# A change to a kernel

A Trainium2 kernel in raw Bass. Each change is traced through the code before it is run; then its result is given, and at the end why.

## The kernel

This version passes the check below. Parts that the changes do not touch are left out, as marked.

~~~python
from contextlib import ExitStack
import concourse.bass as bass
from concourse import mybir
F32 = mybir.dt.float32
F32R = mybir.dt.float32r
I32 = mybir.dt.int32
ALU = mybir.AluOpType
ACT = mybir.ActivationFunctionType
AX = mybir.AxisListType.X
P = 128
NEG = -1e30
SLOPE = 0.2
EPS = 1e-5
def at_least(eng, sem, value):
    if not isinstance(value, int) or value > 0:
        eng.wait_ge(sem, value)
def pause(eng, sem, value, own):
    if not isinstance(value, int) or value > 0:
        eng.wait_ge(sem, value)
        eng.sem_inc(own, 1)
class Steps:
    def __init__(self, eng, sem, per):
        self.eng, self.sem, self.per, self.base, self.k = eng, sem, per, 0, 0
    def unit(self, n):
        assert self.k in (0, self.per), self.k
        self.base, self.k = n * self.per, 0
    def done(self, instruction):
        self.k += 1
        instruction.then_inc(self.sem, 1)
    def wait(self):
        self.eng.wait_ge(self.sem, self.base + self.k)
def graph_net(nc, x, adj, w_proj, w_att, b_att, attn_w, attn_b, w1, b1, w2, b2, g1, beta1, g2, beta2, out):
    B, N, D = x.shape
    H, K2 = w_att.shape
    HK = K2 // 2
    L, _, F = w1.shape
    NT = B * N // P
    GPT = P // N
    KD = D // P
    CF = F // P
    TG = 4
    NG = NT // TG
    TOK = TG * P
    QG = 4
    LAPS = NG // QG
    SLOTS = L * QG
    WC = D + 2 * H
    HC = HK + 1
    RING = 2
# ... lines 50 to 54 left out
    def row(ap, n):
        return ap.rearrange("(a n) -> a n", a=1).broadcast_to([P, n])
    ctx = ExitStack()
    with ctx:
        def sb(name, shape, dt=F32, where=None):
            return (where or ctx).enter_context(nc.sbuf_tensor(name, shape, dt))
        def sem(name):
            return ctx.enter_context(nc.semaphore(name))
        bank = [ctx.enter_context(nc.psum_tensor(f"bank{i}", [P, 512], F32)) for i in range(8)]
        ident = sb("ident", [P, P])
        node_of = sb("node_of", [P, N])
        same_graph = sb("same_graph", [P, P])
        minus_half = sb("minus_half", [P, TG])
        w1_hi, w1_lo = (sb(n, [P, L, KD, F], F32R) for n in ("w1_hi", "w1_lo"))
        w2_hi, w2_lo = (sb(n, [P, L, CF, D], F32R) for n in ("w2_hi", "w2_lo"))
        b1_col = sb("b1_col", [P, L, CF])
        g1_row = sb("g1_row", [P, L, D])
# ... lines 72 to 74 left out
        with first:
# ... lines 76 to 124 left out
            HEAD, LAG = 16, 10
# ... lines 126 to 148 left out
            def _(sp):
# ... lines 150 to 159 left out
                with nc.allow_non_contiguous_dma(reason="small columns, broadcast rows"):
                    for k in range(KD):
                        sp.dma_start(wcat[:, k, 0:D], w_proj[k * P:(k + 1) * P, :]).then_inc(s_cat, 16)
                    for i in range(2):
                        sp.dma_start(watt_row[:, i], w_att[:, i * HK:(i + 1) * HK].rearrange("(a h) k -> a h k", a=1)
                                     .broadcast_to([P, H, HK])).then_inc(s_cat, 16)
# ... lines 166 to 186 left out
            def _(pe):
                def step(tau, t):
                    if isinstance(tau, int) and tau < 2 * L:
# ... lines 190 to 193 left out
                        for c in range(half * CF // 2, (half + 1) * CF // 2):
                            for k in range(KD):
                                mm = pe.matmul(bank[7][:, H * HC + l * CF + c:H * HC + l * CF + c + 1],
                                               raw[:, l, k * F + c * P:k * F + (c + 1) * P], beta1_col[:, l, k:k + 1],
                                               start=(k == 0), stop=(k == KD - 1))
                        mm.then_inc(s_bias, 1)
# ... lines 200 to 208 left out
                    if has(T):
# ... lines 210 to 213 left out
                        for k in range(KD):
                            mm = pe.transpose(bank[r % 2][:, k * P:(k + 1) * P], hrelu[:, r % 2, k * P:(k + 1) * P], ident[:])
                        mm.then_inc(q_tr, 1)
                    T, r = tau - 8, (t - 8)
                    if has(T):
# ... lines 219 to 223 left out
                        for h in range(H):
                            mm = pe.matmul(bank[7][:, h * HC:(h + 1) * HC], weights_T[:, r % 2, h, :],
                                           xh[:, r % 4, h, :], start=True, stop=True)
                        mm.then_inc(q_ag, 1)
                    T, r = tau - 7, (t - 7)
                    if has(T):
                        pe.wait_ge(q_e, 2 * T + 2)
                        at_least(pe, q_ev, 2 * T)
                        for h in range(H):
                            mm = pe.transpose(bank[5 + h // 4][:, (h % 4) * P:(h % 4 + 1) * P], weights[:, h, :], ident[:])
                        mm.then_inc(q_wt, 1)
                    T, r = tau - 3, (t - 3)
                    if has(T):
# ... lines 237 to 242 left out
                        for k in range(KD):
                            for p, (a, w) in enumerate(((hT_hi, wcat_hi), (hT_hi, wcat_lo), (hT_lo, wcat_hi))):
                                mm = pe.matmul(bank[2 + r % 2][:, 0:WC], a[:, r % 2, k * P:(k + 1) * P], w[:, k, :],
# ... lines 246 to 249 left out
            def _(act):
# ... lines 251 to 256 left out
                def step(tau, t):
# ... lines 258 to 274 left out
                    if has(T):
                        act.wait_ge(q_nmr, T + 1)
                        at_least(act, q_tr, T - 1)
                        act.activation(hrelu[:, r % 2, :], xin[:, T % XR, :], ACT.Relu,
                                       bias=nmr[:, r % 4, 0:1], scale=rstd[:, r % 4, 0:1]).then_inc(q_h, 1)
# ... lines 280 to 287 left out
                    if has(T):
                        act.wait_ge(q_wt, T + 1)
                        at_least(act, q_ag, T - 1)
                        for b in range(2):
                            act.copy(weights_T[:, r % 2, 4 * b:4 * b + 4, :].rearrange("p h i -> p (h i)"),
                                     bank[5 + b][:]).then_inc(q_ev, 1)
                    T, r = tau - 10, (t - 10)
                    if has(T):
# ... lines 296 to 298 left out
                        act.activation(x_act[:, T % 8, :],
                                       x_res[:, T % 8, :], ACT.Relu,
                                       bias=nmr[:, (r + 1) % 4, 1:2], scale=rstd[:, (r + 1) % 4, 1:2]).then_inc(q_act, 1)
# ... lines 302 to 310 left out
                    if isinstance(tau, int) and tau == HEAD - 1:
                        act.wait_ge(s_w2, 16 * L)
                        act.sem_inc(s_ready, 1)
                steps(act, step)
            @blk.gpsimd
            def _(pool):
                pool.memset(ident[:], 0.0).then_inc(s_fill, 1)
                pool.memset(node_of[:], 0.0).then_inc(s_fill, 1)
                pool.memset(minus_half[:], -0.5).then_inc(s_const, 1)
# ... lines 320 to 328 left out
                def step(tau, t):
                    S, r = tau - 1, (t - 1)
                    if counted(S):
                        pool.wait_ge(q_mv, S + 1)
                        at_least(pool, q_act, S - 12)
                        pool.tensor_tensor(rstd[:, r % 4, :], vare[:, r % 4, :], minus_half[:, 0:2], ALU.pow).then_inc(q_rs, 1)
                    T, r = tau - 6, (t - 6)
                    if has(T):
                        pool.wait_ge(q_msk, T + 1)
                        at_least(pool, q_d, T)
                        pool.tensor_tensor(scored[:], masked[:], a_src[:, r % 4, :].unsqueeze(2).broadcast_to([P, H, N]),
                                           ALU.add).then_inc(q_sc, 1)
# ... lines 341 to 350 left out
                    if has(T):
                        pool.wait_ge(q_asd, 2 * T + 2)
                        at_least(pool, q_bc, T - 1)
                        pool.tensor_tensor(dst_diag[:, r % 2], node_of[:].unsqueeze(1).broadcast_to([P, H, N]),
                                           a_dst[:, r % 4, :].unsqueeze(2).broadcast_to([P, H, N]), ALU.mult).then_inc(q_diag, 1)
                    T, r = tau - 8, (t - 8)
                    if has(T):
# ... lines 358 to 360 left out
                        pool.tensor_tensor(x_res[:, T % 8, :], headout[:], xin[:, T % XR, :], ALU.add).then_inc(q_res, 1)
# ... lines 362 to 365 left out
            def _(dve):
# ... lines 367 to 370 left out
                dve.wait_ge(s_cat, 16 * (KD + 2))
                done = 0
                for k in range(KD):
                    for i in range(2):
                        if done:
                            dve.wait_ge(s_su, done)
                        dve.tensor_tensor(prod[:], wcat[:, k, 0:D].rearrange("p (h k) -> p h k", h=H), watt_row[:, i],
                                          ALU.mult).then_inc(s_su, 1)
                        dve.wait_ge(s_su, done + 1)
                        dve.tensor_reduce(wcat[:, k, D + i * H:D + (i + 1) * H], prod[:], AX, ALU.add).then_inc(s_su, 1)
# ... lines 381 to 387 left out
                score = Steps(dve, q_vs, 4)
                heads = Steps(dve, q_vh, 2)
                def step(tau, t):
                    scores = tau - 6
                    if has(scores):
                        dve.wait_ge(q_ne, scores + 1)
                        dve.wait_ge(q_bc, scores + 1)
                        at_least(dve, q_sc, scores)
                        dve.tensor_tensor(masked[:], bank[4][:].rearrange("p (h j) -> p h j", h=H),
                                          no_edge[:].unsqueeze(1).broadcast_to([P, H, N]), ALU.add).then_inc(q_msk, 1)
                    S, s = tau - 1, (t - 1)
                    if counted(S):
                        dve.wait_ge(q_mean, S + 1)
                        dve.tensor_scalar(vare[:, s % 4].unsqueeze(2), mv[:, s % 4, :, 1:2], EPS, None, ALU.add).then_inc(q_mv, 1)
                    if has(tau):
                        if t % 4 == 0:
                            pause(dve, q_ld, 32 * (tau // 4 + 1), q_own)
                        dve.bn_stats(stats[:, 0, :], xin[:, tau % XR, :]).then_inc(q_s0, 1)
                    if has(scores):
                        score.unit(scores)
                        dve.wait_ge(q_msk, scores + 1)
# ... lines 409 to 415 left out
                    if isinstance(tau, int) and tau == 2 * L:
                        dve.wait_ge(s_bias, 2 * L)
                        dve.tensor_tensor(b1_col[:].rearrange("p l c -> p (l c)"), bank[7][:, H * HC:H * HC + L * CF],
                                          b1_raw[:].rearrange("p l c -> p (l c)"), ALU.add).then_inc(s_b1, 1)
# ... lines 420 to 425 left out
                    if has(scores):
                        score.wait()
                        score.done(dve.tensor_tensor(top_s[:], top[:], a_src[:, (t - 6) % 4, :], ALU.add))
                    if counted(S):
                        dve.wait_ge(q_rs, S + 1)
                        dve.scalar_tensor_tensor(nmr[:, s % 4].unsqueeze(2), mv[:, s % 4, :, 0:1], -1.0,
                                                 rstd[:, s % 4].unsqueeze(2), ALU.mult, ALU.mult).then_inc(q_nmr, 1)
                    if has(tau - 9):
                        pause(dve, q_res, tau - 8, q_own)
                        dve.bn_stats(stats[:, 1, :], x_res[:, (tau - 9) % 8, :]).then_inc(q_s1, 1)
                    if has(T):
                        heads.wait()
# ... lines 438 to 441 left out
                    if has(tau):
                        pause(dve, q_s0, tau + 1, q_own)
                        last = dve.bn_aggr(mv[:, t % 4, 0, :], stats[:, 0, :])
                    if has(tau - 9):
                        pause(dve, q_s1, tau - 8, q_own)
                        last = dve.bn_aggr(mv[:, t % 4, 1, :], stats[:, 1, :])
                    if counted(tau):
                        last.then_inc(q_mean, 1)
                    T = tau - 5
                    if has(T):
                        dve.tensor_scalar(no_edge[:], adjin[:, T % XR, :], 0.0, NEG, ALU.is_le, ALU.mult).then_inc(q_ne, 1)
                    if has(scores):
                        score.wait()
                        score.done(dve.scalar_tensor_tensor(top_l[:], top_s[:], SLOPE, top_s[:], ALU.mult, ALU.max))
                        dve.wait_ge(q_sc, scores + 1)
                        score.done(dve.scalar_tensor_tensor(leaky[:], scored[:], SLOPE, scored[:], ALU.mult, ALU.max))
                    T, r = tau - 4, (t - 4)
                    if has(T):
# ... lines 460 to 465 left out
                        dve.tensor_tensor(a_src[:, r % 4, :], X[:, D:D + H], batt_row[:], ALU.add).then_inc(q_asd, 1)
                        dve.tensor_copy(a_dst[:, r % 4, :], X[:, D + H:D + 2 * H]).then_inc(q_asd, 1)
                    if has(scores):
                        score.wait()
                        at_least(dve, q_e, 2 * scores)
                        dve.tensor_tensor(shifted[:], leaky[:], top_l[:].unsqueeze(2).broadcast_to([P, H, N]),
                                          ALU.subtract).then_inc(q_d, 1)
                    if splits_w1(tau):
                        part = tau - FIRST_PART
                        l, q = part // 4, part % 4
                        high, low = (w[:, l].rearrange("p c f -> p (c f)")[:, q * W1P:(q + 1) * W1P] for w in (w1_hi, w1_lo))
                        dve.wait_ge(s_whi, part + 1)
                        dve.scalar_tensor_tensor(low, raw[:, l, q * W1P:(q + 1) * W1P], g1_col[:, l, q // 2:q // 2 + 1],
                                                 high.bitcast(F32), ALU.mult, ALU.subtract).then_inc(s_wlo, 1)
                steps(dve, step)
        second = ExitStack()
        with second:
            c1_row, g2_row, beta2_row = (sb(n, [P, L, D], where=second) for n in ("c1_row", "g2_row", "beta2_row"))
            x_cur = sb("x_cur", [P, QG, TG, D], where=second)
            x_fin = sb("x_fin", [P, 2, TG, D], where=second)
            adj_raw = sb("adj_raw", [P, QG, TG, N], I32, where=second)
            mask = sb("mask", [P, QG, TG, N], where=second)
            mask_sum = sb("mask_sum", [P, TG, N], where=second)
            dots = sb("dots", [P, D], where=second)
            s_src, s_dst = (sb(n, [P, TG], where=second) for n in ("s_src", "s_dst"))
            src_b = sb("src_b", [P, TG], where=second)
            diag2 = sb("diag2", [P, TG, N], where=second)
            masked2, scored2, leaky2, shifted2 = (sb(n, [P, TG, N], where=second)
                                                  for n in ("masked2", "scored2", "leaky2", "shifted2"))
            top2, top2_s, top2_l = (sb(n, [P, TG], where=second) for n in ("top2", "top2_s", "top2_l"))
# ... lines 496 to 521 stand in the diff
            s_atT, s_atk, s_agg = sem("attn_T_ready"), sem("attn_T_kept"), sem("aggregated")
            s_inv, s_u, s_sta, s_mva = sem("row_sums"), sem("residual_a"), sem("a_stats"), sem("a_mean_var")
            s_rsa, s_nma, s_n = sem("a_rstd"), sem("a_shift"), sem("n_ready")
            s_nT, s_nhi, s_nlo, s_base = sem("nT"), sem("nT_hi_ready"), sem("nT_lo_ready"), sem("base_ready")
            s_b, s_g2, s_c1 = sem("bias_rows_loaded"), sem("g2_rows_loaded"), sem("c1_row_made")
            b2_row = y_tok[:, 0, 0:L, :]
            blk = second.enter_context(nc.Block())
            def slots(eng, before, some, after):
                before()
                some(0, range(1), False)
                with eng.Fori(0, LAPS - 1) as i:
                    some(i, range(1, SLOTS + 1), False)
                some(LAPS - 1, range(1, SLOTS), True)
# ... lines 535 to 540 stand in the diff
                    n = lap * QG + g
                    sp.dma_start(x_cur[:, g], act_d[:, bass.ts(n, TG), :]).then_inc(s_in[g], 16)
                    sp.dma_start(adj_raw[:, g], adj_v[:, bass.ts(n, TG), :]).then_inc(s_in[g], 16)
                def load_res(lap, g):
                    n = lap * QG + g
                    sp.dma_start(x_fin[:, g % 2], res_d[:, bass.ts(n, TG), :]).then_inc(s_res[g % 2], 16)
                def before():
                    load(0, 0)
                    with nc.allow_non_contiguous_dma(reason="broadcast rows"):
                        for dst, src, done in ((c1_row[:], beta1, s_b), (b2_row, b2, s_b),
                                               (g2_row[:], g2, s_g2), (beta2_row[:], beta2, s_g2)):
                            sp.dma_start(dst.rearrange("p l d -> p (l d)"),
                                         row(src.rearrange("l d -> (l d)"), L * D)).then_inc(done, 16)
# ... lines 554 to 557 left out
                def refill(i, g, last):
                    if not last:
                        pause(sp, s_u, TG * (i * SLOTS + (L - 1) * QG + g + 1), s_own_sp)
                        load(i + 1, g)
                def put_out(i, g, last):
# ... lines 563 to 568 left out
                    elif not last:
                        load_res(i + 1, g - 2)
                def lap(i, last):
                    for g in range(3):
                        refill(i, g, last)
                    put_out(i, 0, last)
                    refill(i, 3, last)
                    for g in range(1, QG):
                        put_out(i, g, last)
                before()
                with sp.Fori(0, LAPS - 1) as i:
                    lap(i, False)
# ... lines 581 to 589 stand in the diff
                    pe.wait_ge(s_at, GPT * (V + 1))
                    for t in range(TG):
                        mm = pe.transpose(ATT_T[:, t * P:(t + 1) * P], attn[:, t, :], ident[:])
                    mm.then_inc(s_atT, 1)
                def aggregate(V, s):
                    l, g = layer_group(s)
                    pe.wait_ge(s_atk, V + 1)
                    for t in range(TG):
                        mm = pe.matmul(AGG[t // 2][:, (t % 2) * D:(t % 2 + 1) * D], attn_T[:, t, :], x_cur[:, g, t, :],
                                       start=True, stop=True)
                    mm.then_inc(s_agg, 1)
                def turn_n(V, s):
                    for k in range(KD):
# ... lines 603 to 628 stand in the diff
                def before():
                    spread(0, 0)
                    turn_attn(0, 0)
                    aggregate(0, 0)
                    spread(1, 1)
                    turn_n(0, 0)
# ... lines 635 to 665 stand in the diff
                        act.activation(y_tok[:, par, t, :], y_tok[:, par, t, :], ACT.Identity, bias=nm_f[:, t:t + 1],
                                       scale=rs_f[:, t:t + 1]).then_inc(s_yn, 1)
                def exp(V, s):
                    act.wait_ge(s_sh, V + 1)
                    at_least(act, s_atT, V)
                    for g in range(GPT):
                        act.activation(attn[g * N:(g + 1) * N, :, g * N:(g + 1) * N],
                                       shifted2[g * N:(g + 1) * N], ACT.Exp).then_inc(s_at, 1)
                def keep_attn(V, s):
                    act.wait_ge(s_atT, V + 1)
                    at_least(act, s_agg, V)
                    act.copy(attn_T[:].rearrange("p t i -> p (t i)"), ATT_T[:]).then_inc(s_atk, 1)
# ... lines 678 to 684 stand in the diff
                        act.wait_ge(s_nT, KD * V + k + 1)
                        act.copy(nT_hi[:, s % 2, k, :], NT_B[k][:]).then_inc(s_nhi, 1)
                def before():
                    act.wait_ge(s_zero, 1)
                    exp(0, 0)
                    keep_attn(0, 0)
                    norm_n(0, 0)
                    split_n(0, 0)
                    exp(1, 1)
# ... lines 694 to 709 stand in the diff
                def after(U):
                    norm_y(U, (SLOTS - 1) % 2, range(TG))
                slots(act, before, some, after)
            @blk.gpsimd
# ... lines 714 to 731 stand in the diff
                        pool.wait_ge(s_x, 2 * U + 6)
                        pool.wait_ge(s_res[g % 2], 16 * (i * (QG // 2) + g // 2 + 1))
                        pool.tensor_tensor(x_fin[:, g % 2], x_fin[:, g % 2], y, ALU.add).then_inc(s_fin, 1)
# ... lines 735 to 782 stand in the diff
                        dve.wait_ge(s_fin, i * QG + s + 1 - (L - 1) * QG)
# ... lines 784 to 804 stand in the diff
                    if ts[0] == 0:
                        if l == 0:
                            dve.wait_ge(s_in[g], 32 * (i + s // SLOTS + 1))
                        else:
                            dve.wait_ge(s_x, 2 * (V - QG) + 6)
                    for t in ts:
                        for j, dst in enumerate((s_src, s_dst)):
                            n = 2 * t + j
                            at_least(dve, s_dots, 8 * V + n)
                            dve.tensor_tensor_reduce(dots[:], x_cur[:, g, t, :], att_row[:, l, j, :], 1.0, 0.0,
                                                     ALU.mult, ALU.add, dst[:, t:t + 1]).then_inc(s_dots, 1)
                def diagonal(i, s):
                    l, g = layer_group(s)
                    V = i * SLOTS + s
                    dve.wait_ge(s_dots, 2 * TG * (V + 1))
                    at_least(dve, s_spread, V)
                    dve.tensor_tensor(diag2[:], node_of[:].unsqueeze(1).broadcast_to([P, TG, N]),
                                      s_dst[:].unsqueeze(2).broadcast_to([P, TG, N]), ALU.mult).then_inc(s_dg, 1)
                    score.unit(V)
                    score.done(dve.tensor_scalar(src_b[:], s_src[:], attb_row[:, l:l + 1], None, ALU.add))
                    if l == 0:
                        score.done(dve.tensor_tensor(mask_sum[:], adj_raw[:, g], node_of[:].unsqueeze(1).broadcast_to([P, TG, N]),
                                                     ALU.add))
                        score.wait()
                        score.done(dve.tensor_scalar(mask[:, g], mask_sum[:], 0.0, NEG, ALU.is_le, ALU.mult))
                        score.wait()
                    else:
                        score.k += 2
                        dve.sem_inc(s_sc, 2)
                def scores(i, s):
                    l, g = layer_group(s)
                    V = i * SLOTS + s
                    score.wait()
                    dve.wait_ge(s_spread, V + 1)
                    score.done(dve.tensor_tensor(masked2[:], SPREAD[:, 0:TG * N].rearrange("p (t j) -> p t j", t=TG), mask[:, g],
                                                 ALU.add))
                    score.wait()
                    score.done(dve.tensor_reduce(top2[:], masked2[:], AX, ALU.max))
                    dve.tensor_tensor(scored2[:], masked2[:], src_b[:].unsqueeze(2).broadcast_to([P, TG, N]),
                                      ALU.add).then_inc(s_scd, 1)
                    score.wait()
                    score.done(dve.tensor_tensor(top2_s[:], top2[:], src_b[:], ALU.add))
                    dve.wait_ge(s_scd, 2 * V + 1)
                    dve.scalar_tensor_tensor(leaky2[:], scored2[:], SLOPE, scored2[:], ALU.mult, ALU.max).then_inc(s_scd, 1)
                    score.wait()
                    score.done(dve.scalar_tensor_tensor(top2_l[:], top2_s[:], SLOPE, top2_s[:], ALU.mult, ALU.max))
                    score.wait()
                    dve.wait_ge(s_scd, 2 * V + 2)
# ... lines 853 to 861 stand in the diff
                    l, g = layer_group(s)
# ... lines 863 to 940 stand in the diff
_OUTS = [((128, 64, 256), 'float32')]
def kernel(**inputs):
    import numpy as _np
    import concourse.bacc as _bacc
    from concourse import mybir as _mybir
# ... lines 946 to 959 left out
~~~

## The check

Each version is built for the chip and then run in the instruction-level simulator with its race detector on. The run must end, and the outputs must be finite and agree with the reference within bounds. A version can fail by a data race, a semaphore race, a deadlock, NaN or inf, wrong values, a read of memory that it has not written, or a refusal by the build. The simulator fills memory that was never written with NaN and refuses most reads of bytes that still belong to an earlier tile.

## Change 1, to the kernel above

~~~diff
--- before.py
+++ after.py
@@ -496,26 +496,27 @@
             attn = sb("attn", [P, TG, P], where=second)
             attn_T = sb("attn_T", [P, TG, P], where=second)
             row_sum, row_inv = (sb(n, [P, TG], where=second) for n in ("row_sum", "row_inv"))
-            n_tok = sb("n_tok", [P, TG, D], where=second)
+            n_tok = sb("n_tok", [P, 2, TG, D], where=second)
             nT_hi, nT_lo = (sb(n, [P, 2, KD, TOK], F32R, where=second) for n in ("nT_hi", "nT_lo"))
-            base = sb("base", [P, 2, TG, D], where=second)
-            hid = sb("hid", [P, RING, TOK], where=second)
-            hid_hi, hid_lo = (sb(n, [P, RING, TOK], F32R, where=second) for n in ("hid_hi", "hid_lo"))
+            HRING = 3
+            hid_hi, hid_lo = (sb(n, [P, HRING, TOK], F32R, where=second) for n in ("hid_hi", "hid_lo"))
             y_tok = sb("y_tok", [P, 2, TG, D], where=second)
             st_a, st_f = (sb(n, [P, TG, 6], where=second) for n in ("st_a", "st_f"))
             mv_a, mv_f = (sb(n, [P, TG, 2], where=second) for n in ("mv_a", "mv_f"))
-            ve_a, ve_f, rs_a, rs_f, nm_a, nm_f = (sb(n, [P, TG], where=second)
-                                                  for n in ("ve_a", "ve_f", "rs_a", "rs_f", "nm_a", "nm_f"))
-            HID, FF = (bank[0], bank[1]), (bank[2], bank[3])
-            SPREAD, ATT_T = bank[4], bank[5]
+            ve_a, ve_f, ng_a, ng_f = (sb(n, [P, TG], where=second) for n in ("ve_a", "ve_f", "ng_a", "ng_f"))
+            rs_a, rs_f, nm_a, nm_f = (sb(n, [P, TG], where=second) for n in ("rs_a", "rs_f", "nm_a", "nm_f"))
+            HID, FF = (bank[0], bank[1], bank[4]), (bank[2], bank[3])
+            SPREAD = ATT_T = bank[5]
             AGG = NT_B = (bank[6], bank[7])
+            LAG = 2
             s_in = [sem(f"group_loaded{g}") for g in range(QG)]
             s_res = [sem(f"res_loaded{i}") for i in range(2)]
             s_out = [sem(f"group_stored{i}") for i in range(2)]
             s_own, s_own_sp, s_zero, s_scd = sem("vector_paused"), sem("sync_paused"), sem("attn_zeroed"), sem("scores_leaky")
-            s_hid, s_gelu, s_split, s_ff = sem("hidden"), sem("gelu"), sem("hidden_split"), sem("ff_chunk")
+            s_hid, s_gelu, s_hi, s_split, s_ff = sem("hidden"), sem("gelu"), sem("hidden_hi"), sem("hidden_split"), sem("ff_chunk")
             s_y = sem("ff_read")
             s_stf, s_mvf, s_rsf, s_nmf, s_yn = sem("y_stats"), sem("y_mean_var"), sem("y_rstd"), sem("y_shift"), sem("y_norm")
+            s_vef, s_vea = sem("y_var_eps"), sem("a_var_eps")
             s_x, s_fin = sem("x_new"), sem("out_ready")
             s_dots, s_dg = sem("dots_done"), sem("dst_diagonal")
             s_spread, s_sc, s_sh, s_at = sem("dst_spread"), sem("score_steps"), sem("shifted_ready"), sem("attn_ready")
@@ -535,6 +536,8 @@
                 after((LAPS - 1) * SLOTS + SLOTS - 1)
             def layer_group(s):
                 return s % SLOTS // QG, s % QG
+            def ahead(s, last):
+                return [not last or s + n < SLOTS for n in (1, 2, 3)]
             @blk.sync
             def _(sp):
                 def load(lap, g):
@@ -581,9 +584,9 @@
                 lap(LAPS - 1, True)
             @blk.tensor
             def _(pe):
-                pe.sem_inc(s_ff, RING)
                 def spread(V, s):
                     pe.wait_ge(s_dg, V + 1)
+                    at_least(pe, s_atk, V)
                     pe.matmul(SPREAD[:, 0:TG * N], same_graph[:], diag2[:].rearrange("p t j -> p (t j)"),
                               start=True, stop=True).then_inc(s_spread, 1)
                 def turn_attn(V, s):
@@ -603,26 +606,27 @@
                         if k == 0:
                             pe.wait_ge(s_n, TG * (V + 1))
                         for t in range(TG):
-                            mm = pe.transpose(NT_B[k][:, t * P:(t + 1) * P], n_tok[:, t, k * P:(k + 1) * P], ident[:])
+                            mm = pe.transpose(NT_B[k][:, t * P:(t + 1) * P], n_tok[:, s % 2, t, k * P:(k + 1) * P], ident[:])
                         mm.then_inc(s_nT, 1)
                 def hidden(U, s, c):
                     l, g = layer_group(s)
                     if c == 0:
                         pe.wait_ge(s_nlo, KD * (U + 1))
-                    pe.wait_ge(s_gelu, CF * U + c + 1)
+                    at_least(pe, s_split, CF * U + c - 2)
                     for k in range(KD):
                         for p, (w, a) in enumerate(((w1_hi, nT_hi), (w1_hi, nT_lo), (w1_lo, nT_hi))):
-                            mm = pe.matmul(HID[c % 2][:], w[:, l, k, c * P:(c + 1) * P], a[:, s % 2, k, :],
+                            mm = pe.matmul(HID[(CF * s + c) % 3][:], w[:, l, k, c * P:(c + 1) * P], a[:, s % 2, k, :],
                                            start=(k == 0 and p == 0), stop=(k == KD - 1 and p == 2))
                     mm.then_inc(s_hid, 1)
                 def output(U, s, c):
                     l, g = layer_group(s)
+                    r = (CF * s + c) % HRING
                     pe.wait_ge(s_split, CF * U + c + 1)
                     if c == 0:
-                        pe.wait_ge(s_y, TG * U + TG)
+                        at_least(pe, s_y, TG * U)
                     for t in range(TG):
                         for p, (a, w) in enumerate(((hid_hi, w2_hi), (hid_hi, w2_lo), (hid_lo, w2_hi))):
-                            mm = pe.matmul(FF[t // 2][:, (t % 2) * D:(t % 2 + 1) * D], a[:, c % RING, t * P:(t + 1) * P],
+                            mm = pe.matmul(FF[t // 2][:, (t % 2) * D:(t % 2 + 1) * D], a[:, r, t * P:(t + 1) * P],
                                            w[:, l, c, :], start=(c == 0 and t % 2 == 0 and p == 0),
                                            stop=(c == CF - 1 and p == 2), skip_group_check=True)
                     mm.then_inc(s_ff, 1)
@@ -635,31 +639,33 @@
                 def some(i, which, last):
                     for s in which:
                         U = i * SLOTS + s
-                        nxt, nxt2 = not last or s + 1 < SLOTS, not last or s + 2 < SLOTS
+                        nxt, nxt2, nxt3 = ahead(s, last)
                         for c in range(CF):
                             hidden(U, s, c)
+                            if c >= LAG:
+                                output(U, s, c - LAG)
                             if nxt and c == 0:
                                 turn_attn(U + 1, s + 1)
-                            if c >= 2:
-                                output(U, s, c - 2)
-                            if nxt and c == CF - 1:
+                            if nxt and c == 1:
+                                aggregate(U + 1, s + 1)
+                            if nxt2 and c == 2:
+                                spread(U + 2, s + 2)
+                            if nxt and c == 5:
                                 turn_n(U + 1, s + 1)
-                            if nxt and c == 2:
-                                aggregate(U + 1, s + 1)
-                            if nxt2 and c == 4:
-                                spread(U + 2, s + 2)
-                        output(U, s, CF - 2)
-                        output(U, s, CF - 1)
+                        for c in range(CF - LAG, CF):
+                            output(U, s, c)
                 slots(pe, before, some, lambda U: None)
             @blk.scalar
             def _(act):
-                act.sem_inc(s_gelu, 2)
                 def gelu(U, s, c):
                     l, g = layer_group(s)
+                    h = HID[(CF * s + c) % 3]
                     act.wait_ge(s_hid, CF * U + c + 1)
-                    act.wait_ge(s_ff, CF * U + c + 1)
-                    act.activation(hid[:, c % RING, :], HID[c % 2][:], ACT.Gelu, bias=b1_col[:, l, c:c + 1])
-                    act.activation(hid_hi[:, c % RING, :], HID[c % 2][:], ACT.Gelu, bias=b1_col[:, l, c:c + 1]).then_inc(s_gelu, 1)
+                    act.activation(h[:], h[:], ACT.Gelu, bias=b1_col[:, l, c:c + 1]).then_inc(s_gelu, 1)
+                def high(U, s, c):
+                    act.wait_ge(s_gelu, CF * U + c + 1)
+                    at_least(act, s_ff, CF * U + c + 1 - HRING)
+                    act.copy(hid_hi[:, (CF * s + c) % HRING, :], HID[(CF * s + c) % 3][:]).then_inc(s_hi, 1)
                 def norm_y(U, par, ts):
                     for t in ts:
                         act.wait_ge(s_nmf, U + 1)
@@ -678,7 +684,7 @@
                 def norm_n(V, s):
                     act.wait_ge(s_nma, V + 1)
                     for t in range(TG):
-                        act.activation(n_tok[:, t, :], n_tok[:, t, :], ACT.Identity, bias=nm_a[:, t:t + 1],
+                        act.activation(n_tok[:, s % 2, t, :], n_tok[:, s % 2, t, :], ACT.Identity, bias=nm_a[:, t:t + 1],
                                        scale=rs_a[:, t:t + 1]).then_inc(s_n, 1)
                 def split_n(V, s):
                     for k in range(KD):
@@ -694,16 +700,17 @@
                 def some(i, which, last):
                     for s in which:
                         U = i * SLOTS + s
-                        nxt, nxt2 = not last or s + 1 < SLOTS, not last or s + 2 < SLOTS
+                        nxt, nxt2, nxt3 = ahead(s, last)
                         for c in range(CF):
                             gelu(U, s, c)
                             if nxt and c == 0:
                                 keep_attn(U + 1, s + 1)
+                            high(U, s, c)
                             if s > 0 and c in (2, 3):
                                 norm_y(U - 1, (s - 1) % 2, range(2 * c - 4, 2 * c - 2))
-                            if nxt and c == 6:
+                            if nxt and c == 4:
                                 norm_n(U + 1, s + 1)
-                            if nxt and c == CF - 1:
+                            if nxt and c == 5:
                                 split_n(U + 1, s + 1)
                         if nxt2:
                             exp(U + 2, s + 2)
@@ -714,18 +721,13 @@
             def _(pool):
                 pool.sem_inc(s_fin, 2)
                 pool.sem_inc(s_x, 4)
-                def rstd_of(dst, src, wait, count, done):
-                    pool.wait_ge(wait, count)
-                    pool.tensor_tensor(dst[:], src[:], minus_half[:], ALU.pow).then_inc(done, 1)
-                def post(i, s, nxt):
+                def post(i, s):
                     l, g = layer_group(s)
                     U = i * SLOTS + s
                     pool.wait_ge(s_yn, TG * (U + 1))
                     y = y_tok[:, s % 2]
                     xg = x_cur[:, g] if l < L - 1 else y
                     pool.tensor_tensor(xg, y, g2_row[:, l].unsqueeze(1).broadcast_to([P, TG, D]), ALU.mult).then_inc(s_x, 1)
-                    if nxt:
-                        rstd_n(U + 2)
                     pool.wait_ge(s_x, 2 * U + 5)
                     pool.tensor_tensor(xg, xg, beta2_row[:, l].unsqueeze(1).broadcast_to([P, TG, D]), ALU.add).then_inc(s_x, 1)
                     if l == L - 1:
@@ -735,48 +737,58 @@
                 def make_base(V, s):
                     l, g = layer_group(s)
                     pool.wait_ge(s_n, TG * (V + 1))
-                    pool.tensor_tensor(base[:, s % 2], n_tok[:], g1_row[:, l].unsqueeze(1).broadcast_to([P, TG, D]),
+                    pool.wait_ge(s_nT, KD * (V + 1))
+                    base = n_tok[:, s % 2]
+                    pool.tensor_tensor(base, base, g1_row[:, l].unsqueeze(1).broadcast_to([P, TG, D]),
                                        ALU.mult).then_inc(s_base, 1)
                     pool.wait_ge(s_base, 2 * V + 1)
-                    pool.tensor_tensor(base[:, s % 2], base[:, s % 2], c1_row[:, l].unsqueeze(1).broadcast_to([P, TG, D]),
+                    pool.tensor_tensor(base, base, c1_row[:, l].unsqueeze(1).broadcast_to([P, TG, D]),
                                        ALU.add).then_inc(s_base, 1)
-                def rstd_n(V):
-                    rstd_of(rs_a, ve_a, s_mva, (TG + 1) * (V + 1), s_rsa)
-                def rstd_y(U):
-                    rstd_of(rs_f, ve_f, s_mvf, (TG + 1) * (U + 1), s_rsf)
+                def scale_n(V):
+                    pool.wait_ge(s_vea, V + 1)
+                    at_least(pool, s_n, TG * V)
+                    pool.tensor_tensor(rs_a[:], ve_a[:], minus_half[:], ALU.pow).then_inc(s_rsa, 1)
+                    pool.wait_ge(s_rsa, V + 1)
+                    pool.tensor_tensor(nm_a[:], ng_a[:], rs_a[:], ALU.mult).then_inc(s_nma, 1)
+                def scale_y(U):
+                    pool.wait_ge(s_vef, U + 1)
+                    at_least(pool, s_yn, TG * U)
+                    pool.tensor_tensor(rs_f[:], ve_f[:], minus_half[:], ALU.pow).then_inc(s_rsf, 1)
+                    pool.wait_ge(s_rsf, U + 1)
+                    pool.tensor_tensor(nm_f[:], ng_f[:], rs_f[:], ALU.mult).then_inc(s_nmf, 1)
                 def before():
                     pool.wait_ge(s_b, 32)
                     pool.tensor_tensor(c1_row[:], c1_row[:], b2_row, ALU.add).then_inc(s_c1, 1)
-                    rstd_n(0)
+                    scale_n(0)
                     pool.wait_ge(s_c1, 1)
-                    make_base(0, 0)
                     pool.wait_ge(s_g2, 32)
                 def some(i, which, last):
                     for s in which:
-                        U, nxt = i * SLOTS + s, not last or s + 1 < SLOTS
+                        U = i * SLOTS + s
+                        nxt, nxt2, nxt3 = ahead(s, last)
+                        make_base(U, s)
                         if s > 0:
-                            rstd_y(U - 1)
-                            post(i, s - 1, nxt)
-                        elif nxt:
-                            rstd_n(U + 1)
+                            scale_y(U - 1)
                         if nxt:
-                            make_base(U + 1, s + 1)
+                            scale_n(U + 1)
+                        if s > 0:
+                            post(i, s - 1)
                 def after(U):
-                    rstd_y(U)
-                    post(LAPS - 1, SLOTS - 1, False)
+                    scale_y(U)
+                    post(LAPS - 1, SLOTS - 1)
                 slots(pool, before, some, after)
             @blk.vector
             def _(dve):
                 dve.memset(attn[:], 0.0).then_inc(s_zero, 1)
-                dve.sem_inc(s_y, TG)
                 score = Steps(dve, s_sc, 7)
-                def split(U, c):
-                    dve.wait_ge(s_gelu, CF * U + c + 3)
-                    dve.tensor_tensor(hid_lo[:, c % RING, :], hid[:, c % RING, :], hid_hi[:, c % RING, :].bitcast(F32),
+                def low(U, s, c):
+                    r = (CF * s + c) % HRING
+                    dve.wait_ge(s_hi, CF * U + c + 1)
+                    dve.tensor_tensor(hid_lo[:, r, :], HID[(CF * s + c) % 3][:], hid_hi[:, r, :].bitcast(F32),
                                       ALU.subtract).then_inc(s_split, 1)
                 def take_y(i, s):
                     U = i * SLOTS + s
-                    dve.wait_ge(s_ff, CF * (U + 1) + RING)
+                    dve.wait_ge(s_ff, CF * (U + 1))
                     dve.wait_ge(s_base, 2 * U + 2)
                     dve.wait_ge(s_x, 2 * U + 2)
                     if 0 <= s - 2 - (L - 1) * QG:
@@ -784,21 +796,20 @@
                     elif s < 2:
                         dve.wait_ge(s_fin, i * QG + s + 1)
                     for t in range(TG):
-                        dve.tensor_tensor(y_tok[:, s % 2, t, :], FF[t // 2][:, (t % 2) * D:(t % 2 + 1) * D], base[:, s % 2, t, :],
+                        dve.tensor_tensor(y_tok[:, s % 2, t, :], FF[t // 2][:, (t % 2) * D:(t % 2 + 1) * D], n_tok[:, s % 2, t, :],
                                           ALU.add).then_inc(s_y, 1)
                 def stats_y(U, s):
                     for t in range(TG):
-                        dve.wait_ge(s_y, TG * (U + 1) + t + 1)
+                        dve.wait_ge(s_y, TG * U + t + 1)
                         dve.bn_stats(st_f[:, t, :], y_tok[:, s % 2, t, :]).then_inc(s_stf, 1)
+                def spread_y(U):
                     pause(dve, s_stf, TG * U + TG, s_own)
+                    at_least(dve, s_nmf, U)
                     for t in range(TG):
                         dve.bn_aggr(mv_f[:, t, :], st_f[:, t, :]).then_inc(s_mvf, 1)
-                    dve.wait_ge(s_mvf, (TG + 1) * U + TG)
-                    dve.tensor_scalar(ve_f[:].unsqueeze(2), mv_f[:, :, 1:2], EPS, None, ALU.add).then_inc(s_mvf, 1)
-                def shift_y(U, s):
-                    dve.wait_ge(s_rsf, U + 1)
-                    dve.scalar_tensor_tensor(nm_f[:].unsqueeze(2), mv_f[:, :, 0:1], -1.0, rs_f[:].unsqueeze(2),
-                                             ALU.mult, ALU.mult).then_inc(s_nmf, 1)
+                    dve.wait_ge(s_mvf, TG * U + TG)
+                    dve.tensor_scalar(ng_f[:].unsqueeze(2), mv_f[:, :, 0:1], -1.0, None, ALU.mult)
+                    dve.tensor_scalar(ve_f[:].unsqueeze(2), mv_f[:, :, 1:2], EPS, None, ALU.add).then_inc(s_vef, 1)
                 def dots_of(i, s, ts):
                     l, g = layer_group(s)
                     V = i * SLOTS + s
@@ -853,9 +864,10 @@
                     at_least(dve, s_at, GPT * V)
                     dve.tensor_tensor(shifted2[:], leaky2[:], top2_l[:].unsqueeze(2).broadcast_to([P, TG, N]),
                                       ALU.subtract).then_inc(s_sh, 1)
-                def sums(V):
+                def row_sums(V):
                     dve.wait_ge(s_at, GPT * (V + 1))
                     dve.tensor_reduce(row_sum[:], attn[:], AX, ALU.add).then_inc(s_inv, 1)
+                def row_invs(V):
                     dve.wait_ge(s_inv, 2 * V + 1)
                     dve.reciprocal(row_inv[:], row_sum[:]).then_inc(s_inv, 1)
                 def residual(i, s):
@@ -863,78 +875,81 @@
                     V = i * SLOTS + s
                     dve.wait_ge(s_agg, V + 1)
                     dve.wait_ge(s_inv, 2 * V + 2)
-                    at_least(dve, s_nT, KD * V)
-                    at_least(dve, s_base, 2 * V - 1)
                     for t in range(TG):
-                        dve.scalar_tensor_tensor(n_tok[:, t, :], AGG[t // 2][:, (t % 2) * D:(t % 2 + 1) * D], row_inv[:, t:t + 1],
-                                                 x_cur[:, g, t, :], ALU.mult, ALU.add).then_inc(s_u, 1)
-                def stats_n(V):
+                        dve.scalar_tensor_tensor(n_tok[:, s % 2, t, :], AGG[t // 2][:, (t % 2) * D:(t % 2 + 1) * D],
+                                                 row_inv[:, t:t + 1], x_cur[:, g, t, :], ALU.mult, ALU.add).then_inc(s_u, 1)
+                def stats_n(V, s):
                     for t in range(TG):
                         dve.wait_ge(s_u, TG * V + t + 1)
-                        dve.bn_stats(st_a[:, t, :], n_tok[:, t, :]).then_inc(s_sta, 1)
+                        dve.bn_stats(st_a[:, t, :], n_tok[:, s % 2, t, :]).then_inc(s_sta, 1)
+                def spread_n(V):
                     pause(dve, s_sta, TG * V + TG, s_own)
+                    at_least(dve, s_nma, V)
                     for t in range(TG):
                         dve.bn_aggr(mv_a[:, t, :], st_a[:, t, :]).then_inc(s_mva, 1)
-                    dve.wait_ge(s_mva, (TG + 1) * V + TG)
-                    dve.tensor_scalar(ve_a[:].unsqueeze(2), mv_a[:, :, 1:2], EPS, None, ALU.add).then_inc(s_mva, 1)
-                def shift_n(V):
-                    dve.wait_ge(s_rsa, V + 1)
-                    dve.scalar_tensor_tensor(nm_a[:].unsqueeze(2), mv_a[:, :, 0:1], -1.0, rs_a[:].unsqueeze(2),
-                                             ALU.mult, ALU.mult).then_inc(s_nma, 1)
+                    dve.wait_ge(s_mva, TG * V + TG)
+                    dve.tensor_scalar(ng_a[:].unsqueeze(2), mv_a[:, :, 0:1], -1.0, None, ALU.mult)
+                    dve.tensor_scalar(ve_a[:].unsqueeze(2), mv_a[:, :, 1:2], EPS, None, ALU.add).then_inc(s_vea, 1)
                 def split_n(V, s):
                     for k in range(KD):
                         dve.wait_ge(s_nhi, KD * V + k + 1)
                         dve.tensor_tensor(nT_lo[:, s % 2, k, :], NT_B[k][:], nT_hi[:, s % 2, k, :].bitcast(F32),
                                           ALU.subtract).then_inc(s_nlo, 1)
                 def before():
-                    for V in range(2):
-                        dots_of(0, V, range(TG))
-                        diagonal(0, V)
-                        scores(0, V)
-                        if V == 0:
-                            sums(0)
-                            residual(0, 0)
-                            stats_n(0)
-                            shift_n(0)
+                    dots_of(0, 0, range(TG))
+                    diagonal(0, 0)
+                    scores(0, 0)
+                    dots_of(0, 1, range(TG))
+                    diagonal(0, 1)
+                    row_sums(0)
+                    row_invs(0)
+                    residual(0, 0)
+                    stats_n(0, 0)
+                    spread_n(0)
+                    scores(0, 1)
                     split_n(0, 0)
+                    dots_of(0, 2, range(TG))
+                    diagonal(0, 2)
                 def some(i, which, last):
                     for s in which:
                         U = i * SLOTS + s
-                        nxt, nxt2 = not last or s + 1 < SLOTS, not last or s + 2 < SLOTS
+                        nxt, nxt2, nxt3 = ahead(s, last)
                         if s > 0:
                             take_y(i, s - 1)
-                        if nxt2:
-                            dots_of(i, s + 2, range(0, 2))
-                        split(U, 0)
+                        if nxt:
+                            row_sums(U + 1)
                         if s > 0:
                             stats_y(U - 1, s - 1)
-                        split(U, 1)
+                        if nxt:
+                            row_invs(U + 1)
                         if s > 0:
-                            shift_y(U - 1, s - 1)
-                        if nxt2:
-                            dots_of(i, s + 2, range(2, 4))
-                            diagonal(i, s + 2)
-                        split(U, 2)
+                            spread_y(U - 1)
+                        low(U, s, 0)
+                        low(U, s, 1)
                         if nxt:
-                            sums(U + 1)
                             residual(i, s + 1)
-                        split(U, 3)
+                            stats_n(U + 1, s + 1)
+                        low(U, s, 2)
                         if nxt:
-                            stats_n(U + 1)
-                        split(U, 4)
-                        if nxt:
-                            shift_n(U + 1)
+                            spread_n(U + 1)
+                        low(U, s, 3)
                         if nxt2:
                             scores(i, s + 2)
-                        split(U, 5)
-                        split(U, 6)
-                        split(U, 7)
+                        low(U, s, 4)
+                        low(U, s, 5)
                         if nxt:
                             split_n(U + 1, s + 1)
+                        low(U, s, 6)
+                        if nxt3:
+                            dots_of(i, s + 3, range(0, 2))
+                        low(U, s, 7)
+                        if nxt3:
+                            dots_of(i, s + 3, range(2, 4))
+                            diagonal(i, s + 3)
                 def after(U):
                     take_y(LAPS - 1, SLOTS - 1)
                     stats_y(U, SLOTS - 1)
-                    shift_y(U, SLOTS - 1)
+                    spread_y(U)
                 slots(dve, before, some, after)
 _INS = ['x', 'adj', 'L0_gnn_W_proj', 'L0_gnn_W_att', 'L0_gnn_b_att', 'L1_gnn_attn_w', 'L1_gnn_attn_b', 'L1_gnn_W1',
         'L1_gnn_b1', 'L1_gnn_W2', 'L1_gnn_b2', 'L1_gnn_g1', 'L1_gnn_beta1', 'L1_gnn_g2', 'L1_gnn_beta2']
~~~

### Trace

1. Hunks in order.
- Buffers: `n_tok` gains a slot dimension. `base` and `hid` go. `hid_hi`/`hid_lo` get 3 slots. `ng_a`/`ng_f` are new.
- PSUM: `HID` = banks 0, 1, 4. `SPREAD = ATT_T = bank[5]`.
- Semaphores `s_hi`, `s_vef`, `s_vea` are new; `ahead(s, last)` is new.
- PE: primings go, `spread` also waits on `s_atk`, `hidden` waits on `s_split`, `s % 2` and `% 3` indices appear, and the slots are reordered.
- ACT: gelu in place in PSUM, then `high` copies to `hid_hi`. `norm_n` is at c=4, `split_n` at c=5.
- Pool: `scale_n`/`scale_y` compute rstd and shift. `make_base` works in place in `n_tok`.
- DVE: `low`, `spread_y`, `spread_n`, `row_sums`/`row_invs`. `dots_of` and `diagonal` now run three units ahead, while `scores` stays two ahead.

2. Sizes. `_OUTS` shows B=128, N=64, D=256, so NT=64, NG=16, LAPS=4, KD=2. The old `split(U, 0..7)` gives CF=8. The left-out lines do not print L; L=3 would give SLOTS=12. SBUF per partition changes by +4 KiB (`n_tok`), −8 (`base`), −4 (`hid`) and +4 (`hid_hi`, `hid_lo`), apart from 32 bytes for `ng_*`. It shrinks, so no sum is needed.

3. Does the `% 3` index survive the lap edge? The index uses `CF * s`, while the counts use `CF * U`. With L=3, s=12 c=7 is chunk 103, 103 % 3 = 1; next s=1 c=0 is 8 % 3 = 2. The sequence continues, as 96 is divisible by 3. With another L not divisible by 3 it would slip. L is not printed, so no finding rests here.

4. HID reuse. `at_least(pe, s_split, CF * U + c - 2)` covers chunk c−3, the previous holder of the bank. ACT's in-place gelu waits on `s_hid`, `high` on `s_gelu`, and `low` on `s_hi`. Each access to one bank is thus chained across engines, so no bank collision. `hid_hi` reuse: `s_ff >= CF*U+c-2` means output c−3 is done, and that output itself waited for its `low`. Also ordered. ScalarE and VectorE write 4-byte data and read PSUM legally.

5. Bank 5. `spread(V)` waits `s_atk >= V`, so the ACT read of unit V−1 is over. `turn_attn(V)` waits on `s_at`, whose `exp` waited on `s_sh`, which follows DVE's read of SPREAD in `scores(V)`. In U=0 the order is turn_attn(1), aggregate(1), spread(2). This alternates properly.

6. Banks 6 and 7. `aggregate(U+1)` sits behind `hidden(U, s, 0)`, which waited `s_nlo >= KD*(U+1)`; the split of unit U has been read. `turn_n` waits on `s_n`, which follows the residual's read.

7. `n_tok` slots. `residual(U+1)` writes slot (U+1)%2, last read by `take_y(U-1)` earlier on the DVE, and `stats_y` waits for its `s_y`. `make_base` waits for `s_n` and `s_nT`, so the transposes have read the slot. `take_y` waits `s_base >= 2U+2`. `nm_a` and `rs_a` rewrites wait `s_n >= TG*V`; `ve_a`/`ng_a` rewrites wait `s_nma >= V`. `ng_a` has no increment, but the following `ve_a` instruction on the same in-order DVE queue carries `s_vea`; ScalarE/VectorE queues are strict FIFO in the Trainium skill's PSUM page, though FIFO issue alone is the weaker claim. The passing kernel's increment-free `hid` activation was covered by the same shape, which does not by itself prove this one.

8. Progress of U=1. DVE takes y(0), row sums(2), stats, `low` 0 and 1, then `residual(2)`, which needs `aggregate` after PE's hidden(1). That PE step needs only ACT's `keep_attn` after gelu 0. `scores(3)` needs `spread(3)` after PE's c=2, whose output(0) needs `low` 0. `split_n` after `low` 5 needs `turn_n` at c=5, after output(3). Pool's `scale_n(2)` needs `spread_n(2)` after `low` 2. No cycle in this trip.

9. The `Steps` object next. `diagonal` has `score.unit(V)` and the first three steps; `scores` has none, only `score.wait()` and the last four. In `before`: diagonal(0), scores(0) give k=7; diagonal(1), scores(1) give 7; diagonal(2) leaves k=3. In `some(0, range(1))`: scores(2) brings k to 7, then diagonal(3) sets base = 21, k = 3. The assertion `self.k in (0, self.per)` holds everywhere.

10. What does the loop body see? `base` is Python state, fixed when `with eng.Fori(0, LAPS - 1) as i:` is built, once. The first `scores` in the body is at s=1, `scores(i, 3)`, and it comes before any `score.unit` in that body. It uses base = 21, the plain integer left by `diagonal(0, 3)`. Its waits are therefore `s_sc` ≥ 24, 25, 26, 27 in every iteration. Iteration i=0: V=3, wanted base 21, correct. Iteration i=1 with SLOTS=12: V=15, wanted base 105, so 108, 109 and so on. The emitted values are long passed.

11. Does another wait rescue V=15? The body is `score.done(... masked2[:] ...)`, `score.wait()`, `score.done(dve.tensor_reduce(top2[:], masked2[:], ...))`. Between the write of `masked2` and its read only that stale wait stands. `s_spread` comes before the write and `s_scd` after. The Trainium skill's VectorE page says that the DRAIN does not make a same-engine read-after-write safe; a semaphore is needed here. `scored2` likewise reads `masked2`; `top2_l` reads `top2_s` behind another stale wait. The old code ran `diagonal` and `scores` for the same unit in the same slot, so `unit` always preceded them; moving `diagonal` to `s + 3` separated them across the back edge. For any L the first loop slot is s=1, so this does not depend on L.

12. After the loop, the last lap's first `scores(3, 3)` inherits base from `diagonal(i, SLOTS + 3)`, an expression in the loop variable used outside its loop. With i=2 it would equal 39*7, the right number; with i=3 it would ask for 51*7+3 and never be met. Which of these holds, or whether the builder objects, is not settled by printed lines. It is met later in the run than step 11.

13. Remaining places: `dots_of(i, 12..14)` wait on `s_in` for the next lap, whose refills wait on `s_u` of units already passed; `dots_of(V)` for l>0 waits `s_x >= 2(V-4)+6`, met by `post(U-1)`. `mask[:, g]` is rewritten by diagonal(12) at s=9, after scores(8) at s=6. Nothing earlier fails.

14. Weighing. The stale integer base at the loop's first `scores` removes the waits for `masked2` and `top2` from iteration 1 on, on every schedule. That should be reported as an unordered write and read of SBUF. A hang or build objection from step 12 is the alternative. The forecast is a data race on `masked2`.

Verdict before the run: it fails with a data race (chance of passing: 4 in 100).

### Result

The version failed with a data race.

~~~text
RaceCondition: Single-core race (core 0)
READ(masked2) without proper synchronization with prior op WRITE(masked2) which is DVE instruction #2167, but this READ is only synchronized with DVE instructions through #2163.
Prior Instruction I-11189 : DVE TensorTensor wait:S[dst_spread]>=R[DVE_tmp_11186] out=[dt.float32@masked2_set:[[256, 128], [1, 256]]] in=[dt.float32@bank5_set:[[512, 128], [1, 256]], dt.float32@mask_set+768:[[1024, 128], [1, 256]]] op=AluOpType.add  update:S[score_steps]++1
Current Instruction I-11191 : DVE TensorReduce wait:S[score_steps]>=25 out=[dt.float32@top2_set:[[4, 128], [1, 4]]] in=[dt.float32@masked2_set:[[256, 128], [64, 4], [1, 64]]] op=AluOpType.max axis=AxisListType.X  update:S[score_steps]++1
~~~

## Trying a fix

Steps 9 to 11 found this fault. The message's stale `S[score_steps]>=25` is base 21 plus 4: the `TensorReduce` read of `masked2` is synchronized only through DVE #2163, short of write #2167. A repair must give `scores` its own unit's base; step 12's leaked expression needs it too.

~~~diff
--- before.py
+++ after.py
@@ -846,4 +846,5 @@
                     l, g = layer_group(s)
                     V = i * SLOTS + s
+                    score.base = V * score.per
                     score.wait()
                     dve.wait_ge(s_spread, V + 1)
~~~

Each `scores` now waits for 7V+3 through 7V+7, computed from its own lap index, both in the loop and in the last lap. `k` is 3 at every entry, so the counts match the increments and `diagonal` still meets its assertion. The added register expressions are a small build risk. A hidden fault elsewhere in the reordered slots, such as buffer reuse across the back edge, remains the larger risk, but the printed waits appear to cover it. Chance of passing: 78 in 100.

The patched version passed the check.

The pass confirms that the stale base in `scores` was the fault. Each of its five waits now asks for its own unit's steps, which cures the fault; no overlap and no part of the change is given up. Step 12's inherited base is replaced as well, but no run showed that it would have failed. The other hunks passed only together, and the patched version was not run on a chip.

## Why change 1 failed

The deciding rule is that a DVE instruction that reads what an earlier DVE instruction wrote, with no explicit drain between them, needs a semaphore wait that covers the write. It comes from the Trainium skill's VectorE page, where stale reads were measured without one. A chip could be harmed too (not run).

Before the change, `diagonal(i, s + 2)` ran before `scores(i, s + 2)` in the same slot. Its `score.unit(V)` therefore set the base from the current `i` ahead of each use.

The trace in hindsight. The forecast was right, and steps 9 to 11 decided it.

Step 10 miscounts: "24, 25, 26, 27". `scores` holds five `score.wait()` calls, so the values are 24, 25, 26, 27 and 28.

Steps 10, 12 and 13 use SLOTS = 12, which rests on an unprinted L; the finding does not need it. The range in step 13 stops short: in the loop body `s` runs to SLOTS, so with SLOTS = 12 `dots_of(i, 15)` waits on the next lap's load as well. Its refill also waits for a unit already passed, so nothing else changes.

Step 7 leaves the increment-free `ng_a` write on a weak argument. The patched version keeps that write and passes the race detector, so the check does not object to it.

Step 12's possible second fault, the base inherited by the last lap, was not reached and stays unproved.

To carry over. When a change moves the call that sets build-time counter state to a different slot from its user, check the first use inside a `Fori` body traced once: a base that changes from lap to lap must come from the current loop variable, not from Python state left before the loop.
